# A change to a kernel

A Trainium2 kernel in raw Bass. Each change is traced through the code before it is run; then its result is given, and at the end why.

## The inputs

From the reference program:

~~~python
kernel_name = 'mk_recurrent_d1_jaxref_r8_7c90e2'
_drawn_inputs = setup_inputs
def setup_inputs(seed: int=0):
    np.random.seed(seed)
    _w = jnp.asarray
    def _L0_attn_setup():
        import jax, jax.numpy as jnp
        import numpy as np
        D_MODEL = 256
        NUM_HEADS = 16
        HEAD_DIM = D_MODEL // NUM_HEADS
        SCALE = HEAD_DIM ** (-0.5)
        ALPHA = 1.0
        key = jax.random.key(seed)
        ks = jax.random.split(key, 9)
        B, T = (2, 256)
        s = 0.02
        w = lambda k: jax.random.normal(k, (D_MODEL, D_MODEL), jnp.float32) * s
        b = lambda k: jax.random.normal(k, (D_MODEL,), jnp.float32) * s
        return {'x': jax.random.normal(ks[0], (B, T, D_MODEL), jnp.float32), 'q_w': w(ks[1]), 'q_b': b(ks[2]), 'k_w': w(ks[3]), 'k_b': b(ks[4]), 'v_w': w(ks[5]), 'v_b': b(ks[6]), 'o_w': w(ks[7]), 'o_b': b(ks[8])}
    _L0_attn_in = _L0_attn_setup()
    def _L0_ffn_setup():
        import jax, jax.numpy as jnp
        import numpy as np
        NUM_EXPERTS = 8
        HIDDEN = 256
        INTER = 256
        TOP_K = 2
        key = jax.random.key(seed)
        ks = jax.random.split(key, 7)
        hidden_states = jax.random.normal(ks[0], (4, 256, HIDDEN), dtype=jnp.float32)
        gate_w = jax.random.normal(ks[1], (HIDDEN, NUM_EXPERTS), dtype=jnp.float32) * 0.02
        fc1_w = jax.random.normal(ks[2], (NUM_EXPERTS, HIDDEN, INTER), dtype=jnp.float32) * 0.02
        fc1_b = jnp.zeros((NUM_EXPERTS, INTER), dtype=jnp.float32)
        fc2_w = jax.random.normal(ks[3], (NUM_EXPERTS, INTER, HIDDEN), dtype=jnp.float32) * 0.02
        fc2_b = jnp.zeros((NUM_EXPERTS, HIDDEN), dtype=jnp.float32)
        alpha = jax.random.normal(ks[4], (NUM_EXPERTS,), dtype=jnp.float32)
        return {'hidden_states': hidden_states, 'gate_w': gate_w, 'fc1_w': fc1_w, 'fc1_b': fc1_b, 'fc2_w': fc2_w, 'fc2_b': fc2_b, 'alpha': alpha}
    _L0_ffn_in = _L0_ffn_setup()
    _d = {'L0_attn_x': _L0_attn_in['x'], 'L0_attn_q_w': _L0_attn_in['q_w'], 'L0_attn_q_b': _L0_attn_in['q_b'], 'L0_attn_k_w': _L0_attn_in['k_w'], 'L0_attn_k_b': _L0_attn_in['k_b'], 'L0_attn_v_w': _L0_attn_in['v_w'], 'L0_attn_v_b': _L0_attn_in['v_b'], 'L0_attn_o_w': _L0_attn_in['o_w'], 'L0_attn_o_b': _L0_attn_in['o_b'], 'L0_ffn_gate_w': _L0_ffn_in['gate_w'], 'L0_ffn_fc1_w': _L0_ffn_in['fc1_w'], 'L0_ffn_fc1_b': _L0_ffn_in['fc1_b'], 'L0_ffn_fc2_w': _L0_ffn_in['fc2_w'], 'L0_ffn_fc2_b': _L0_ffn_in['fc2_b'], 'L0_ffn_alpha': _L0_ffn_in['alpha']}
    _x0 = _d['L0_attn_x']
    _d['L0_attn_x'] = jax.random.normal(jax.random.fold_in(jax.random.key(seed), 1), (4, 1024, 256), dtype=_x0.dtype)
    del _x0
    return _d
def setup_inputs(seed=0):
    import zlib
    import numpy as np
    out = dict(_drawn_inputs(seed))
    spreads = {'L0_ffn_fc1_b': (0.0, 0.8), 'L0_ffn_fc2_b': (0.0, 0.8)}
    factors = {'L0_attn_q_w': 8.0,
     'L0_attn_q_b': 8.0,
     'L0_attn_k_w': 8.0,
     'L0_attn_k_b': 8.0,
     'L0_attn_v_w': 8.0,
     'L0_attn_v_b': 8.0,
     'L0_attn_o_w': 8.0,
     'L0_attn_o_b': 8.0,
     'L0_ffn_gate_w': 8.0,
     'L0_ffn_fc1_w': 8.0,
     'L0_ffn_fc2_w': 8.0,
     'L0_ffn_alpha': 8.0}
    for name, (base, spread) in spreads.items():
        noise = np.random.default_rng([zlib.crc32(name.encode()), seed]).standard_normal(out[name].shape)
        drawn = base * np.exp(spread * noise) if base else spread * noise
        out[name] = jnp.asarray(drawn.astype(out[name].dtype))
    for name, factor in factors.items():
        out[name] = (out[name] * factor).astype(out[name].dtype)
    return out
~~~

## The kernel

This version passes the check below. Parts that the changes do not touch are left out, as marked.

~~~python
import concourse.bass as bass
from concourse import mybir
from contextlib import ExitStack
fp32 = mybir.dt.float32
bf16 = mybir.dt.bfloat16
i32 = mybir.dt.int32
ALU = mybir.AluOpType
ACT = mybir.ActivationFunctionType
AX = mybir.AxisListType
P = 128
B, T, D = 4, 1024, 256
H, HD = 16, 16
E = 8
KT = D // P
TB = T // P
NT = B * TB
HQ = 4
NQ = B * H // HQ
QF = HQ * HD
SCALE = HD ** -0.5
EPS = 1e-5
NEG = -3.0e38
BANK = 512
K_PART = (0, 0, 1, 1, 0, 2)
Q_PART = (0, 1, 0, 1, 2, 0)
NSPLIT = 3
# ... lines 27 to 46 left out
SLOT = {(k, u): HQ * (k % 2) + ((u + 2) % HQ if k == 0 else u) for k, u, _ in UNITS}
NSLOT = 2 * HQ
BATCH_STEP = (10, 18, 26, 34, NU + 2)
EXTRA_ITEM = (6, 14, 30)
PIECE_BANKS = SCORE_BANKS = 3
assert len(BATCH_STEP) == NTY
COUNT_STEP = 7
EVACUATE = 5
# ... lines 55 to 60 stand in the diff
    items += [("piece", ahead + 1, i) for i in range(AHEAD_OF_MAXIMA)] + [("maxima", ahead, 0)]
# ... lines 62 to 68 stand in the diff
ROUNDS = 4
FIRST_TAIL = 1 + AUG * ROUNDS
LAST_ITEM = PRO + WIN * (NQ - 2) + len(stream(1, more=1))
SLOTS = (2 * B * T + E * (P - 1)) // P
SLOTS += -SLOTS % 8
CH = 4
STEP = 2 * CH
ST = 3
MOVES = (0, 3, 6, 8)
assert ROUNDS * MOVES[-1] == NT
PIECE = 2 * P
A_PIECES = KT * T // PIECE
# ... lines 81 to 87 stand in the diff
DEEP = 4
PAIRS = TB // 2
assert DEEP == PAIRS
def rnd_of(n, j):
    return n // CH if isinstance(n, int) else LOOP_ROUND[0] * (STEP // CH) + j // CH
# ... lines 93 to 123 left out
def attention_moe_kernel(nc, x, wqT, wkT, wvT, woT, qb, kb, vb, ob, gate, w1, b1, w2, b2, alpha,
# ... lines 125 to 128 left out
    with ctx:
        def sb(name, shape, dt=fp32):
            return ctx.enter_context(nc.sbuf_tensor(name, shape, dt))
        def sem(name):
            return ctx.enter_context(nc.semaphore(name))
        k_parts = nc.dram_tensor("k_parts", [NSPLIT, NQ * QF, T], bf16).ap()
        q_parts = nc.dram_tensor("q_parts", [NSPLIT, NQ * QF, T], bf16).ap()
        xn_dram = nc.dram_tensor("xn_dram", [B * T, D], fp32).ap()
        a_dram = nc.dram_tensor("a_dram", [B * D, T], fp32).ap()
# ... lines 138 to 144 stand in the diff
        a_f = a_dram.rearrange("(b k p) t -> p b k t", k=KT, p=P)
        y_t = y_dram[0:2 * B * T, :].rearrange("(t p k) d -> p t (k d)", p=P, k=2)
        wq_sb = sb("wq_sb", [P, KT, D])
        wk_sb = sb("wk_sb", [P, KT, D])
        wvg_sb = sb("wvg_sb", [P, KT, D + E])
        wo_sb = sb("wo_sb", [P, KT, D])
        qb_sb = sb("qb_sb", [P, KT])
        kb_sb = sb("kb_sb", [P, KT])
        kbs_sb = sb("kbs_sb", [P, KT])
# ... lines 154 to 165 left out
        logits = sb("logits", [P, NT, E])
        weight = sb("weight", [P, NT, 2])
        slot = sb("slot", [P, NT, 2], i32)
        tile_expert = sb("tile_expert", [P, SLOTS], i32)
        y_row_of = sb("y_row_of", [P, SLOTS], i32)
        y_row = sb("y_row", [P, NT, 2], i32)
        slot_now = sb("slot_now", [P, ST, 2], i32)
# ... lines 173 to 178 stand in the diff
        def cut(cols, dt=fp32):
            words = cols if dt == fp32 else cols // 2
            a = arena[:, at[0]:at[0] + words]
            at[0] += words
            assert at[0] <= ARENA
            return a if dt == fp32 else a.bitcast(dt)
        def cut_parts():
            return [cut(NSPLIT * BANK, bf16).rearrange("p (s t) -> p s t", s=NSPLIT) for _ in range(4)]
        parts = [cut_parts()]
# ... lines 188 to 191 left out
        xb = [cut(CT * D).rearrange("p (t d) -> p t d", d=D) for _ in range(CHUNKS)]
        xnb = [cut(CT * D).rearrange("p (t d) -> p t d", d=D) for _ in range(CHUNKS)]
        whole = [[cut(BANK) for _ in range(4)] for _ in range(CHUNKS)]
        at[0] = after_probs
        gat = [cut(NT * E).rearrange("p (t e) -> p t e", e=E) for _ in range(6)]
        ahead_in, of_tile = [cut(NT * E).rearrange("p (t e) -> p t e", e=E) for _ in range(2)]
        col = [cut(NT) for _ in range(8)]
        need = cut(E * NT).rearrange("p (e k) -> p e k", e=E)
# ... lines 200 to 205 stand in the diff
        upto_tile = gat[5]
        slot_f = cut(NT * 2).rearrange("p (t k) -> p t k", k=2)
        assert at[0] <= after_probs + 2 * CHUNKS * CT * D
        at[0] = 0
        probs = [cut(T) for _ in range(NSLOT)]
        assert at[0] == after_probs and HQ * T <= last_parts
        oT = cut(T)
# ... lines 213 to 231 left out
        aug = sb("aug", [P, 2 * AUG, HQ, T], bf16)
        k_aug = [aug[:, n, :, :] for n in range(AUG)]
        q_aug = [aug[:, AUG + n, :, :] for n in range(AUG)]
# ... lines 235 to 241 left out
        msplit = sb("msplit", [P, NSPLIT * TB * HQ], bf16)
        mT = sb("mT", [NSPLIT * TB * HQ, P], bf16)
        stats = sb("stats", [P, CHUNKS, CT, 6])
        mv = sb("mv", [P, CHUNKS, CT, 2])
# ... lines 246 to 251 stand in the diff
        def piece_bank(base, i):
            return bank(((base if isinstance(base, int) else PRO) + i) % PIECE_BANKS)
# ... lines 254 to 265 stand in the diff
        m_step = sem("m_step")
        passed = sem("passed")
# ... lines 268 to 274 stand in the diff
        ones_set = sem("ones_set"); vq_ready = sem("vq_ready")
        aug_in = [sem(f"aug_in{n}") for n in range(AUG)]
        piece_done = sem("piece_done"); piece_used = sem("piece_used")
        m_split = sem("m_split"); mT_ready = sem("mT_ready"); m_in = sem("m_in")
        s_done = sem("s_done"); exp_done = sem("exp_done")
        pv_done = sem("pv_done"); o_out = sem("o_out")
        o_stored = sem("o_stored"); sums_in = sem("sums_in"); inverse_ready = sem("inverse_ready")
        inverse_out = sem("inverse_out"); inverse_in = sem("inverse_in"); a_normed = sem("a_normed")
        y_rows_ready = sem("y_rows_ready"); xg_in = [sem(f"xg_in{n}") for n in range(CH)]
        t1_done = sem("t1_done"); xgT_out = sem("xgT_out"); l1_done = sem("l1_done"); h_out = sem("h_out")
        g_done = sem("g_done"); w1_ready = sem("w1_ready"); l2_done = sem("l2_done")
        y_out = sem("y_out"); y_stored = [sem(f"y_stored{n}") for n in range(CH)]
        x_all_in = sem("x_all_in"); a_in = [sem(f"a_in{b}") for b in range(B)]
        ya_in = [sem(f"ya_in{n}") for n in range(DEEP)]
        s_proj = sem("s_proj"); s_used = sem("s_used"); y_scaled = sem("y_scaled")
        gsum_done = sem("gsum_done"); silu_done = sem("silu_done"); sg_done = sem("sg_done")
        fin_done = sem("fin_done"); stored = sem("stored")
        SIDES = [(side, m) for side in range(2) for m in range(KT)]
        e_index = num_sb[:, 0:E]
# ... lines 294 to 300 left out
        y_row_f = num_sb[:, at_num:at_num + 2 * NT]
# ... lines 302 to 307 left out
        def many_zeros(n):
            return bass.AP(zeros[:, :].tensor, zeros[:, :].offset,
                           [list(zeros[:, :].ap[0]), [0, n], [1, D]])
        best, first, second, gap, gexp, where, norm, low = col
        block = ctx.enter_context(nc.Block())
        @block.sync
        def _(sp):
            for c in range(CHUNKS):
                sp.sem_inc(parts_out[c], 16 * 4)
                sp.sem_inc(xn_out[c], 16)
            sp.sem_inc(o_stored, 16 * 2 * HQ)
            def load_x_chunk(b, c):
                sp.dma_start(xb[c], x_t[:, bass.ds(TB * b + CT * c, CT), :]).then_inc(x_in[c], 16)
# ... lines 321 to 335 left out
            for n in range(AUG):
                sp.dma_start(k_aug[n][DATA_ROWS:SCORE_ROWS], k_rows).then_inc(consts_in, 16)
                sp.dma_start(q_aug[n][DATA_ROWS:ALL_ROWS], q_rows).then_inc(consts_in, 16)
            sp.dma_start(slot_dram, empty_rows).then_inc(table_out, 16)
# ... lines 340 to 346 stand in the diff
                    dst = (k_parts, q_parts)[side]
                    sp.dma_start(dst[:, bass.ds(b * D + m * P, P), c * BANK:(c + 1) * BANK].rearrange("s p t -> p s t"),
                                 parts[c][n]).then_inc(parts_out[c], 16)
                    if n == 2 and more == 0:
                        load_maxima(0, 0)
                    if n == 0 and more > 0:
# ... lines 353 to 367 stand in the diff
                    dst = k_aug[n][SCORE_ROWS + s:SCORE_ROWS + s + 1, :, :]
                    rows = mT[s * TB * HQ:(s + 1) * TB * HQ, :]
                    sp.dma_start(dst.rearrange("o h (t i) -> o (h t) i", t=TB), rows).then_inc(m_in, 16)
            def store_quad(q):
                sp.wait_ge(o_out, q + 2)
                for h in range(HQ):
                    row = 2 * HD * h
                    sp.dma_start(a_dram[bass.ds(QF * q + HD * h, HD), :], oT[row:row + HD, :]).then_inc(o_stored, 16)
# ... lines 376 to 386 left out
            def load_inverses(n, b):
# ... lines 388 to 390 left out
                per = P // HD
                for g in range(per):
                    row = inv_dram[KT * per * b + g:KT * per * b + g + 1, :]
                    sp.dma_start(inverse[HD * g:HD * (g + 1), :, :],
                                 bass.AP(row.tensor, row.offset, [[0, HD], [per * T, KT], [1, T]])
# ... lines 396 to 409 stand in the diff
                sp.wait_ge(parts_out[c], 16 * 4 * (B + 1))
            def window(q, n, also=lambda: None):
                if not isinstance(q, int) or q + 2 < NQ:
                    sp.wait_ge(s_done, NU * q + 1)
                    load_quad(q + 2, (n + 2) % AUG)
                if not isinstance(q, int) or q > 0:
# ... lines 416 to 420 left out
            with sp.Fori(0, ROUNDS) as t:
                for r in range(AUG):
                    window(AUG * t + r + 1, (r + 1) % AUG)
                    per = E // ROUNDS
                    if r < per:
                        for dst, src in ((w1_sb, w1), (w2_sb, w2)):
                            sp.dma_start(dst[:, bass.ds((per * t + r) * KT, KT), :],
                                         src[per * t + r, :, :].rearrange("(k p) n -> p k n", p=P)).then_inc(moe_w_in, 16)
                    else:
                        for dst, src in ((b1_sb, b1), (b2_sb, b2)):
                            sp.dma_start(dst[:, bass.ds(per * t, per), :],
                                         src[:, bass.ds(per * t, per), :]).then_inc(moe_w_in, 16)
# ... lines 433 to 444 left out
            sp.wait_ge(scattered, 16 * 4 * NT)
            def load_tile(n, j):
                sp.wait_ge(t1_done, n + 1)
                sp.dma_start(xg[j], xs_dram[bass.ts(n, P), :]).then_inc(xg_in[j], 16)
# ... lines 449 to 461 left out
            def load_x_pair(m):
                sp.dma_start(x_all[:, bass.ts(m, 2), :], x_t[:, bass.ts(m, 2), :]).then_inc(x_all_in, 16)
# ... lines 464 to 470 left out
            def load_y(m, j):
                sp.dma_start(ya[j].rearrange("p t k d -> p t (k d)"), y_t[:, bass.ts(m, 2), :]).then_inc(ya_in[j], 16)
            for j in range(CH):
                sp.wait_ge(y_stored[j], 16 * (SLOTS // CH))
            for j in range(PAIRS):
                load_y(j, j)
            def pair_of_tiles(t, j, last):
# ... lines 478 to 482 left out
                sp.dma_start(out_t[:, bass.ts(m, 2), :], x_all[:, bass.ts(m, 2), :]).then_inc(stored, 16)
# ... lines 484 to 488 left out
            sp.wait_ge(stored, 16 * NT // 2)
        @block.gpsimd
        def _(pool):
            pool.sem_inc(split_done, 8)
            pool.sem_inc(fin_done, DEEP)
            nc.gpsimd.memset(zeros[:, :], 0.0).then_inc(zeros_set, 1)
            for n in range(AUG):
# ... lines 496 to 508 stand in the diff
                for c in range(CHUNKS):
                    chunk(b, c)
            def take_v(q, n):
                nc.gpsimd.tensor_copy(v_q[n][:, :, :, 0:HD],
                                      v_all[:, q, :, :].rearrange("p t (h d) -> p t h d", d=HD)
# ... lines 514 to 517 left out
            pool.wait_ge(v_out, NT + 1)
            take_v(0, 0)
            step = [0]
            def after(ins):
                step[0] += 1
                ins.then_inc(route_step, 1)
                pool.wait_ge(route_step, step[0])
            def total(dst, src):
                n = src.shape[-1]
                while n > 2:
                    half = (n + 1) // 2
# ... lines 529 to 534 left out
            src, dst, by = gat[4], upto_tile, 1
            while by < NT:
                nc.gpsimd.tensor_copy(dst[:, 0:by, :], src[:, 0:by, :])
                after(nc.gpsimd.tensor_tensor(dst[:, by:, :], src[:, by:, :], src[:, 0:NT - by, :], ALU.add))
                src, dst, by = dst, src, 2 * by
            assert src is upto_tile
            pool.sem_inc(summed, 1)
# ... lines 542 to 554 left out
            pool.sem_inc(routed, 1)
            next_v(0, 0)
            def normalise(b, n):
                if n == 0:
                    pool.wait_ge(inverse_in, 16 * P // HD * (b + 1))
                    pool.wait_ge(a_in[b], 16)
                k, cols = n * PIECE // T, slice(n * PIECE % T, n * PIECE % T + PIECE)
                ins = nc.gpsimd.tensor_tensor(a_all[:, b, k, cols], a_all[:, b, k, cols], inverse[:, k, cols], ALU.mult)
                if n == A_PIECES - 1:
# ... lines 564 to 570 stand in the diff
                for r in range(AUG):
                    q = AUG * t + r + 1
                    first_tile, count = MOVES[-1] * t + MOVES[r], MOVES[r + 1] - MOVES[r]
                    now = bass.ds(first_tile, count)
                    pool.dma_start(x_move[:, 0:count, :], xn_t[:, now, :]).then_inc(x_moved, 16)
# ... lines 576 to 580 left out
                    pool.sem_inc(passed, 1)
                    for s in range(count):
                        for k in range(2):
                            nc.gpsimd.indirect_dma_start(
                                out=xs_dram, in_=x_move[:, s, :], in_offset=None,
                                out_offset=bass.IndirectOffsetOnAxis(ap=slot_now[:, s, k:k + 1], axis=0)
                                ).then_inc(scattered, 16)
                            nc.gpsimd.indirect_dma_start(
                                out=slot_dram, in_=y_row_now[:, s, k:k + 1], in_offset=None,
                                out_offset=bass.IndirectOffsetOnAxis(ap=slot_now[:, s, k:k + 1], axis=0)
                                ).then_inc(scattered, 16)
                    pool.wait_ge(scattered, 16 * 4 * first_tile + 16 * 4 * count)
                    pool.sem_inc(passed, 1)
# ... lines 594 to 601 left out
            def scatter_outputs(t, first):
                for j in range(CH):
                    if not first:
                        pool.wait_ge(y_stored[j], 16 * t)
                    nc.gpsimd.tensor_copy(y_rows[:, j:j + 1], y_row_of[:, bass.ds(CH * t + j, 1)]).then_inc(y_rows_ready, 1)
                    pool.wait_ge(y_rows_ready, CH * t + j + 1)
                    pool.sem_inc(passed, 1)
                    pool.wait_ge(y_out, CH * t + j + 3)
                    pool.sem_inc(passed, 1)
                    nc.gpsimd.indirect_dma_start(
                        out=y_dram, in_=ysb[j], in_offset=None,
                        out_offset=bass.IndirectOffsetOnAxis(ap=y_rows[:, j:j + 1], axis=0)).then_inc(y_stored[j], 16)
# ... lines 614 to 619 left out
            pool.wait_ge(x_all_in, 16 * NT // 2)
            with pool.Fori(0, B) as t:
                for j in range(PAIRS):
                    m = PAIRS * t + j
                    pool.wait_ge(sg_done, m + 1 + DEEP)
                    pool.sem_inc(passed, 1)
                    tokens = x_all[:, bass.ts(m, 2), :]
                    nc.gpsimd.tensor_tensor(tokens, tokens, so[j].rearrange("p (t d) -> p t d", d=D),
                                            ALU.add).then_inc(fin_done, 1)
        @block.scalar
        def _(act):
            act.sem_inc(proj_out, 2)
            act.sem_inc(exp_done, SCORE_BANKS)
            act.sem_inc(o_out, 1)
            act.sem_inc(xgT_out, 2)
            def roots(i):
                act.wait_ge(var_ready, i + 1)
                nc.scalar.activation(std[:, :], veps[:, :], ACT.Sqrt).then_inc(std_ready, 1)
# ... lines 638 to 670 stand in the diff
                act.wait_ge(o_stored, 16 * 2 * HQ * (q + 1))
                act.wait_ge(pv_done, NTY * q + NTY + 3)
                nc.scalar.activation(oT, bank(6, 2), ACT.Copy).then_inc(o_out, 1)
            def window(q, first=False):
                for i in range(NU):
                    k, u, unit = UNITS[i // 2]
                    half = slice(i % 2 * BANK, (i % 2 + 1) * BANK)
                    if first and k == 1 and u == 0 and i % 2 == 0:
                        act.wait_ge(parts_out[1], 16 * 4 * (B + 1))
# ... lines 680 to 686 left out
                    nc.scalar.activation(probs[SLOT[k, u]][:, half], score_bank(q, i), ACT.Exp).then_inc(exp_done, 1)
# ... lines 688 to 705 left out
            def x_evacuate(n, j):
                act.wait_ge(t1_done, n + 1 + CH)
                nc.scalar.activation(xgT[j % CH], bank(j % 2)[:, 0:D], ACT.Copy).then_inc(xgT_out, 1)
# ... lines 709 to 711 left out
            def take_weights(n, j):
                e = act.value_load(tile_expert[0:1, bass.ds(n, 1)], min_val=0, max_val=E - 1)
                if not isinstance(n, int) or n >= 2:
                    act.wait_ge(l1_done, n - 1)
                    act.sem_inc(passed, 1)
                nc.scalar.activation(w1_now[j % 2], w1_sb[:, bass.ds(e * KT, KT), :], ACT.Copy).then_inc(w1_ready, 1)
# ... lines 718 to 721 left out
            def scale_first(t, j):
# ... lines 723 to 725 left out
                act.sem_inc(passed, 1)
                for i in range(2):
                    ins = nc.scalar.activation(gsum[j][:, i * D:(i + 1) * D], ya[j][:, i, 0, :], ACT.Identity,
                                               scale=weight[:, bass.ds(2 * m + i, 1), 0])
# ... lines 730 to 735 left out
        def _(dve):
            dve.sem_inc(v_out, 1)
            dve.sem_inc(piece_used, PIECE_BANKS)
            dve.sem_inc(h_out, 2)
            dve.sem_inc(y_out, 2)
            dve.sem_inc(s_used, DEEP)
            dve.sem_inc(sg_done, DEEP)
            def statistics(i, b, c):
                dve.wait_ge(x_in[c], 16 * b + 16)
                if not isinstance(i, int) or i >= CHUNKS:
                    dve.wait_ge(xn_ready, i - 1)
# ... lines 747 to 778 stand in the diff
                nc.vector.tensor_tensor(v_all[:, bass.ts(b, HQ), at_, :],
# ... lines 780 to 794 stand in the diff
                        inverse_roots(i + 2, c)
            mparts = [msplit[:, s * TB * HQ:(s + 1) * TB * HQ].rearrange("p (h t) -> p h t", t=TB)
                      for s in range(NSPLIT)]
            def reduce_piece(s, banks, piece):
                dve.wait_ge(piece_done, s + 1)
                ib, lo, h, heads, width = PIECES[piece]
                src = banks[:, 0:heads * width].rearrange("p (h j) -> p h j", h=heads)
                col_ = ib if lo + width == P * (ib + 1) else TB // 2 + ib
                nc.vector.tensor_reduce(mxa[:, h:h + heads, col_], src, AX.X, ALU.max).then_inc(piece_used, 1)
            def split_maxima(q, s):
# ... lines 805 to 810 left out
                nc.vector.tensor_tensor(mrest[:, :, :], mxa[:, :, 0:TB], mparts[0], ALU.subtract).then_inc(m_step, 1)
# ... lines 812 to 814 left out
                nc.vector.tensor_tensor(mparts[2], mrest[:, :, :], mparts[1], ALU.subtract).then_inc(m_split, 1)
            def take_maxima(q, s, banks):
# ... lines 817 to 821 left out
                dve.sem_inc(piece_used, 1)
            def invert_sums(n, lo, hi):
                dve.wait_ge(sums_in, 16 * n + 16)
                nc.vector.reciprocal(sums[:, lo:hi, :], sums[:, lo:hi, :]).then_inc(inverse_ready, 1)
            def follow_item(q, base, i, item):
                what, d, piece = item
                s, banks = base + i, piece_bank(base, i)
                if what == "maxima":
                    take_maxima(q + d, s, banks)
                else:
                    if piece == 0 and i > 0:
                        dve.wait_ge(m_split, q + d)
# ... lines 834 to 849 stand in the diff
                    for _ in range(items_at(i, n)):
                        s, item = next(ahead_of_windows)
                        follow_item(0, 0, s, item)
                return after_step
            for b in range(PLAIN, B):
                for c in range(CHUNKS):
                    chunk(b, c, (B - b) * CHUNKS - c - 1, next_items(CHUNKS * (b - PLAIN) + c))
            dve.wait_ge(consts_in, 16 * NCONST)
            step = [0]
            def after(ins):
                step[0] += 1
                ins.then_inc(gate_step, 1)
                dve.wait_ge(gate_step, step[0])
            dve.wait_ge(v_out, NT + 1)
            for c in range(CHUNKS):
                dve.wait_ge(xn_out[c], 16 * (B + 1))
# ... lines 866 to 875 left out
            nc.vector.tensor_tensor(gap, second, best, ALU.subtract).then_inc(gap_ready, 1)
            after(nc.vector.tensor_tensor(picked_b[:, :, :], gat[1], gat[3], ALU.add))
            dve.sem_inc(picked, 1)
            def place_experts():
# ... lines 880 to 883 left out
                dve.sem_inc(shares_ready, 1)
                dve.wait_ge(summed, 1)
                after(nc.vector.tensor_tensor(need, spread(upto_tile[:, NT - 1, :], NT), over(multiples, E), ALU.is_gt))
                after(nc.vector.tensor_reduce(tiles, need, AX.X, ALU.add))
                after(nc.vector.tensor_tensor(ahead, over(tiles, E), is_ahead, ALU.mult))
                after(nc.vector.tensor_reduce(base, ahead, AX.X, ALU.add))
                after(nc.vector.tensor_tensor(upto, base, tiles, ALU.add))
                after(nc.vector.tensor_scalar(base, base, float(P), None, ALU.mult))
                after(nc.vector.tensor_tensor(full, spread(tile_index, E - 1), over(upto[:, 0:E - 1], SLOTS),
                                              ALU.is_ge))
# ... lines 894 to 903 stand in the diff
            follow(0, PRO, stream(1), first=True)
            with dve.Fori(0, ROUNDS) as t:
                for r in range(AUG):
                    q = AUG * t + r + 1
                    follow(q, PRO + WIN * q, stream(1))
            for q in range(FIRST_TAIL, NQ - 1):
                follow(q, PRO + WIN * q, stream(1, more=NQ - 1 - q))
            def h_evacuate(n, j):
                e = dve.value_load(tile_expert[0:1, bass.ds(n, 1)], min_val=0, max_val=E - 1)
                dve.wait_ge(l1_done, n + 1)
                nc.vector.tensor_tensor(hid[j % CH], bank(2 + j % 2)[:, 0:D], b1_sb[:, e, :], ALU.add).then_inc(h_out, 1)
            def y_evacuate(n, j):
# ... lines 916 to 921 left out
                nc.vector.tensor_tensor(ysb[j % CH], bank(6 + j % 2)[:, 0:D], b2_sb[:, e, :], ALU.add).then_inc(y_out, 1)
# ... lines 923 to 926 left out
            def add_second(t, j):
                m = PAIRS * t + j
                dve.wait_ge(y_scaled, m + 1)
                for i in range(2):
                    part = gsum[j][:, i * D:(i + 1) * D]
                    ins = nc.vector.scalar_tensor_tensor(part, ya[j][:, i, 1, :], weight[:, bass.ds(2 * m + i, 1), 1],
                                                         part, ALU.mult, ALU.add)
                ins.then_inc(gsum_done, 1)
            def product(t, j):
# ... lines 936 to 938 left out
                nc.vector.tensor_tensor(so[j].rearrange("p (t d) -> p t d", d=D),
                                        bank(j).rearrange("p (t d) -> p t d", d=D), over(ob_sb[:, :], 2),
                                        ALU.add).then_inc(s_used, 1)
                dve.wait_ge(s_used, m + 1 + DEEP)
                dve.wait_ge(silu_done, m + 1)
                nc.vector.tensor_tensor(so[j], so[j], gsum[j], ALU.mult).then_inc(sg_done, 1)
            in_turn(dve, add_second, product)
        @block.tensor
        def _(pe):
            pe.sem_inc(xpose_done, 2)
            pe.sem_inc(s_done, 1)
            pe.sem_inc(pv_done, 3)
            pe.sem_inc(t1_done, CH)
            def transposes(i, c, k):
                if not isinstance(i, int) or i > 0 or k > 0:
                    pe.wait_ge(xT_ready, 2 * i + k)
                pe.wait_ge(xn_ready, i + 1)
                for t in range(CT):
                    ins = nc.tensor.transpose(bank(6)[:, t * P:(t + 1) * P], xnb[c][:, t, k * P:(k + 1) * P], idf[:, :])
                ins.then_inc(xpose_done, 1)
            def project(i, c, n):
                side, m = SIDES[n]
                pe.wait_ge(xT_ready, 2 * i + 2)
                pe.wait_ge(proj_out, 4 * i + n + 1)
# ... lines 963 to 965 left out
                ins.then_inc(proj_done, 1)
# ... lines 967 to 972 left out
            def chunk(b, c, more=B * CHUNKS, item=lambda n: None):
                i = CHUNKS * b + c
                for n in range(4):
                    project(i, c, n)
                    item(2 * n)
                    if n == 2 and more > 0:
                        transposes(i + 1, 1 - c, 0)
                    values(i, c, n)
                    item(2 * n + 1)
                    if n == 2 and more > 0:
                        transposes(i + 1, 1 - c, 1)
            pe.wait_ge(ident_in, 16)
# ... lines 985 to 993 stand in the diff
                for h in range(heads):
                    out_ = banks[:, h * width:(h + 1) * width]
                    diagonal = lo + width == P * (ib + 1)
                    ins = nc.tensor.matmul(out_, k_aug[n][0:SCORE_ROWS, h0 + h, ib * P:(ib + 1) * P],
                                           q_aug[n][0:SCORE_ROWS, h0 + h, lo:lo + width], start=True, stop=not diagonal)
# ... lines 999 to 1006 left out
            def send(q, n, s, banks, item):
# ... lines 1008 to 1010 left out
                else:
                    if piece == 0:
                        pe.wait_ge(aug_in[(n + d) % AUG], 192 * filled(q + d) + 192)
# ... lines 1014 to 1083 left out
            def next_items(i):
                def after_step(n):
                    for _ in range(items_at(i, n)):
                        s, item = next(ahead_of_windows)
                        send(0, 0, s, piece_bank(s, 0), item)
                return after_step
            for b in range(PLAIN, B):
                for c in range(CHUNKS):
                    chunk(b, c, (B - b) * CHUNKS - c - 1, next_items(CHUNKS * (b - PLAIN) + c))
            pe.wait_ge(ones_set, AUG)
            window(0, 0, PRO, stream(1), first=True)
            with pe.Fori(0, ROUNDS) as t:
                in_loop[0] = t
                for r in range(AUG):
                    q = AUG * t + r + 1
                    window(q, (r + 1) % AUG, PRO + WIN * q, stream(1))
            for q in range(FIRST_TAIL, NQ):
                window(q, q % AUG, PRO + WIN * q, stream(1, more=NQ - 1 - q))
# ... lines 1102 to 1137 left out
            pe.wait_ge(y_out, SLOTS + 2)
# ... lines 1139 to 1148 left out
def kernel(**inputs):
# ... lines 1150 to 1152 left out
    def rows(n, m):
# ... lines 1154 to 1167 left out
    row = np.arange(P)[:, None]
# ... lines 1169 to 1207 left out
~~~

## The check

Each version is built for the chip and then run in the instruction-level simulator with its race detector on. The run must end, and the outputs must be finite and agree with the reference within bounds. A version can fail by a data race, a semaphore race, a deadlock, NaN or inf, wrong values, a read of memory that it has not written, or a refusal by the build. The simulator fills memory that was never written with NaN and refuses most reads of bytes that still belong to an earlier tile. The race detector takes semaphore waits and drains, with what follows from them, as order. Queue order serves between TensorE's matmuls and transposes, except in the row-tile case below; on another engine it does not order a compute instruction's write after an earlier compute instruction's read, whatever the distance. It also counts as data races, when nothing orders them, two engines on one PSUM bank and 32-partition quadrant, reads included; two matmuls from different row tiles of one tiling mode into one bank and quadrant; and two Pool instructions in which different Q7 cores both read or both write the same 16 partitions, the cores being counted from each operand's start partition. A wait on an engine's compute instruction covers its earlier compute instructions. Most reads of SBUF or PSUM bytes last written under another tensor's name are refused, padding included.

## Change 1, to the kernel above

~~~diff
--- before.py
+++ after.py
@@ -55,6 +55,7 @@
 AHEAD = 16
 AHEAD_OF_MAXIMA = 6
 EXPERTS_ITEM = 16
+PADS_ITEM = 24
 INVERT_ITEM = 4
 def stream(ahead, more=2):
     items = [("piece", ahead, i) for i in range(AHEAD if ahead else 0, NP)]
@@ -62,7 +63,7 @@
     items += [("piece", ahead + 1, i) for i in range(AHEAD_OF_MAXIMA, AHEAD)]
     return [item for item in items if item[1] <= more]
 PRO = len(stream(0))
-SKIP = 7
+SKIP = 12
 WIN = len(stream(1))
 assert WIN % PIECE_BANKS == 0 and NU % SCORE_BANKS == 0 and WIN == NU + len(EXTRA_ITEM)
 AUG = 3
@@ -81,7 +82,8 @@
 CT = BANK // P
 CHUNKS = 2
 assert CHUNKS * CT == TB
-PLAIN = 2
+PLAIN = 1
+ZERO_TILES = 8
 WEIGHTS = ("wk", "wq", "qb", "kb", "vb", "wv", "gate")
 CONSTS = ("idb", "mask", "maskT", "before", "num", "alpha", "wo", "ob")
 NCONST = len(CONSTS) + 2 * AUG
@@ -138,7 +140,7 @@
         sum_dram = nc.dram_tensor("sum_dram", [NQ * HQ, T], fp32).ap()
         inv_dram = nc.dram_tensor("inv_dram", [NQ * HQ, T], fp32).ap()
         slot_dram = nc.dram_tensor("slot_dram", [P * SLOTS, 1], i32).ap()
-        xs_dram = nc.dram_tensor("xs_dram", [SLOTS * P, D], fp32).ap()
+        xs_dram = nc.dram_tensor("xs_dram", [(SLOTS + E) * P, D], fp32).ap()
         y_dram = nc.dram_tensor("y_dram", [2 * B * T + SLOTS * P, D], fp32).ap()
         xn_t = xn_dram.rearrange("(t p) d -> p t d", p=P)
         xs_t = xs_dram.rearrange("(n p) d -> p n d", p=P)
@@ -173,6 +175,7 @@
         y_row_now = sb("y_row_now", [P, ST, 2], i32)
         y_rows = sb("y_rows", [P, CH], i32)
         zeros = sb("zeros", [P, D])
+        pad_slot = sb("pad_slot", [P, E], i32)
         ARENA = 16 * 1024
         arena = sb("arena", [P, ARENA])
         at = [0]
@@ -200,6 +203,7 @@
         ahead = cut(E * E).rearrange("p (e f) -> p e f", e=E)
         full = cut(SLOTS * (E - 1)).rearrange("p (n e) -> p n e", e=E - 1)
         some = [cut(E) for _ in range(3)]
+        pad_f, past = [cut(E) for _ in range(2)]
         expert_f = cut(SLOTS)
         picked_b = cut(NT * E, bf16).rearrange("p (t e) -> p t e", e=E)
         tiles, base, upto = some
@@ -246,6 +250,7 @@
         veps = sb("veps", [P, CT])
         std = sb("std", [P, CT])
         rstd = sb("rstd", [P, CHUNKS, CT])
+        shift = sb("shift", [P, CHUNKS, CT])
         ps = ctx.enter_context(nc.psum_tensor("ps", [P, 8 * BANK], fp32))
         def bank(n, k=1):
             return ps[:, n * BANK:(n + k) * BANK]
@@ -254,12 +259,12 @@
         def score_bank(q, i):
             return bank(i % 6) if is_last(q) else bank(PIECE_BANKS + i % SCORE_BANKS)
         ident_in = sem("ident_in"); weights_in = sem("weights_in"); consts_in = sem("consts_in")
-        bias_ready = sem("bias_ready")
+        bias_ready = sem("bias_ready"); wk_scaled = sem("wk_scaled")
         x_in = [sem(f"x_in{c}") for c in range(CHUNKS)]; rstd_ready = sem("rstd_ready")
         var_ready = sem("var_ready"); std_ready = sem("std_ready"); xn_ready = sem("xn_ready")
         xn_out = [sem(f"xn_out{c}") for c in range(CHUNKS)]
         xpose_done = sem("xpose_done"); xT_ready = sem("xT_ready")
-        proj_done = sem("proj_done"); proj_out = sem("proj_out"); split_done = sem("split_done")
+        proj_done = sem("proj_done"); first_done = sem("first_done"); proj_out = sem("proj_out"); split_done = sem("split_done")
         parts_out = [sem(f"parts_out{c}") for c in range(CHUNKS)]
         v_done = sem("v_done"); v_out = sem("v_out")
         ln_step = sem("ln_step"); split_step = sem("split_step"); gate_step = sem("gate_step")
@@ -268,7 +273,7 @@
         gap_ready = sem("gap_ready"); gexp_ready = sem("gexp_ready")
         picked = sem("picked"); counted = sem("counted"); counts_out = sem("counts_out"); shares_ready = sem("shares_ready")
         route_step = sem("route_step"); summed = sem("summed"); bases_ready = sem("bases_ready"); routed = sem("routed")
-        zeros_set = sem("zeros_set"); xs_zero = sem("xs_zero"); table_out = sem("table_out")
+        zeros_set = sem("zeros_set"); pads_ready = sem("pads_ready"); xs_zero = sem("xs_zero"); table_out = sem("table_out")
         rows_ready = sem("rows_ready"); x_moved = sem("x_moved"); scattered = sem("scattered")
         table_in = sem("table_in")
         moe_w_in = sem("moe_w_in")
@@ -340,7 +345,7 @@
             def store_normalised(i, b, c):
                 sp.wait_ge(xn_ready, i + 1)
                 sp.dma_start(xn_t[:, bass.ds(TB * b + CT * c, CT), :], xnb[c]).then_inc(xn_out[c], 16)
-            def chunk(b, c, more=B * CHUNKS):
+            def chunk(b, c, more):
                 i = CHUNKS * b + c
                 for n, (side, m) in enumerate(SIDES):
                     sp.wait_ge(split_done, 4 * i + n + 9)
@@ -353,15 +358,23 @@
                         store_normalised(i + 1, b + c, 1 - c)
                         if more > 2:
                             load_x_chunk(b + c + 1, 1 - c)
+                    if b == PLAIN:
+                        if c == 0 and n == 0:
+                            for half in range(CHUNKS):
+                                sp.wait_ge(parts_out[half], 16 * 4 * (PLAIN + 1))
+                        for g in range(3 * n, 3 * n + 3):
+                            load_rows(c, c, g)
             store_normalised(0, 0, 0)
             load_x_chunk(1, 0)
+            def load_rows(q, n, g):
+                rows = slice(HD * (g // 2), HD * (g // 2 + 1))
+                aug, src, part = ((k_aug, k_parts, K_PART), (q_aug, q_parts, Q_PART))[g % 2]
+                sp.dma_start(aug[n][rows, :, :],
+                             src[part[g // 2], bass.ts(q, QF), :].rearrange("(h d) t -> d h t", d=HD)
+                             ).then_inc(aug_in[n], 16)
             def load_quad(q, n):
-                for g in range(len(K_PART)):
-                    rows = slice(HD * g, HD * (g + 1))
-                    for aug, src, part in ((k_aug, k_parts, K_PART[g]), (q_aug, q_parts, Q_PART[g])):
-                        sp.dma_start(aug[n][rows, :, :],
-                                     src[part, bass.ts(q, QF), :].rearrange("(h d) t -> d h t", d=HD)
-                                     ).then_inc(aug_in[n], 16)
+                for g in range(2 * len(K_PART)):
+                    load_rows(q, n, g)
             def load_maxima(q, n):
                 sp.wait_ge(mT_ready, q + 1)
                 for s in range(NSPLIT):
@@ -396,14 +409,7 @@
                                  ).then_inc(inverse_in, 16)
             def load_a(b):
                 sp.dma_start(a_all[:, b, :, :], a_f[:, b, :, :]).then_inc(a_in[b], 16)
-            with sp.Fori(0, PLAIN) as b:
-                for c in range(CHUNKS):
-                    chunk(b, c)
-            for c in range(CHUNKS):
-                sp.wait_ge(parts_out[c], 16 * 4 * 2)
-            load_quad(0, 0)
-            load_quad(1, 1)
-            for b in range(PLAIN, B):
+            for b in range(B):
                 for c in range(CHUNKS):
                     chunk(b, c, (B - b) * CHUNKS - c - 1)
             for c in range(CHUNKS):
@@ -496,13 +502,12 @@
                 nc.gpsimd.memset(v_q[n][:, :, :, HD:2 * HD], 1.0).then_inc(ones_set, 1)
             def chunk(b, c):
                 i = CHUNKS * b + c
-                many = SLOTS // (B * CHUNKS)
-                pool.dma_start(xs_t[:, bass.ts(i, many), :], many_zeros(many)).then_inc(xs_zero, 16)
                 for n in range(4):
-                    pool.wait_ge(split_step, 8 * i + 2 * n + 2)
+                    pool.wait_ge(split_step, 4 * i + n + 1)
                     nc.gpsimd.tensor_tensor(parts[c][n][:, 2, :], whole[c][n], parts[c][n][:, 1, :],
                                             ALU.subtract).then_inc(split_done, 1)
             pool.wait_ge(zeros_set, 1)
+            pool.dma_start(xs_t[:, SLOTS - ZERO_TILES:SLOTS, :], many_zeros(ZERO_TILES)).then_inc(xs_zero, 16)
             pool.wait_ge(consts_in, 16 * NCONST)
             nc.gpsimd.tensor_copy(y_row[:, :, :], y_row_f.rearrange("p (t k) -> p t k", k=2)).then_inc(rows_ready, 1)
             with pool.Fori(0, B) as b:
@@ -564,7 +569,13 @@
                     ins.then_inc(a_normed, 1)
             for c in range(CHUNKS):
                 pool.wait_ge(xn_out[c], 16 * (B + 1))
-            pool.wait_ge(xs_zero, 16 * B * CHUNKS)
+            pool.wait_ge(xs_zero, 16)
+            pool.wait_ge(pads_ready, 1)
+            for e in range(E):
+                nc.gpsimd.indirect_dma_start(
+                    out=xs_dram, in_=zeros[:, :], in_offset=None,
+                    out_offset=bass.IndirectOffsetOnAxis(ap=pad_slot[:, e:e + 1], axis=0)).then_inc(xs_zero, 16)
+            pool.wait_ge(xs_zero, 16 + 16 * E)
             pool.wait_ge(table_out, 16)
             pool.wait_ge(rows_ready, 1)
             with pool.Fori(0, ROUNDS) as t:
@@ -638,33 +649,47 @@
             def take_transposed(i, c, k):
                 act.wait_ge(xpose_done, 2 * i + k + 3)
                 nc.scalar.activation(xnT[c][:, k, :], bank(6), ACT.Copy).then_inc(xT_ready, 1)
-            def chunk(b, c, more=B * CHUNKS):
+            def normalise(i, b, c):
+                act.wait_ge(rstd_ready, i + 1)
+                if i > 0:
+                    act.wait_ge(xpose_done, 2 * i)
+                act.wait_ge(xn_out[c], 16 * b + 16)
+                for t in range(CT):
+                    ins = nc.scalar.activation(xnb[c][:, t, :], xb[c][:, t, :], ACT.Identity,
+                                               bias=shift[:, c, t:t + 1], scale=rstd[:, c, t:t + 1])
+                ins.then_inc(xn_ready, 1)
+            def second_part(i, n):
+                act.wait_ge(proj_out, 4 * i + n + 3)
+                nc.scalar.activation(parts[i % CHUNKS][n][:, 1, :], whole[i % CHUNKS][n], ACT.Copy).then_inc(split_step, 1)
+            def chunk(b, c, more):
                 i = CHUNKS * b + c
                 act.wait_ge(parts_out[c], 64 * b + 64)
                 for n, (side, m) in enumerate(SIDES):
                     act.wait_ge(proj_done, 4 * i + n + 1)
-                    act.wait_ge(split_done, 4 * i + n + 1)
-                    bias = (kbs_sb, qb_sb)[side][:, m:m + 1]
-                    scale = (SCALE, 1.0)[side]
-                    nc.scalar.activation(whole[c][n], bank(4 + n % 2), ACT.Identity, bias=bias, scale=scale)
-                    nc.scalar.activation(parts[c][n][:, 0, :], bank(4 + n % 2), ACT.Identity, bias=bias,
-                                         scale=scale).then_inc(proj_out, 1)
+                    nc.scalar.activation(parts[c][n][:, 0, :], bank(4 + n % 2), ACT.Identity,
+                                         bias=(kbs_sb, qb_sb)[side][:, m:m + 1]).then_inc(first_done, 1)
+                    if n > 0:
+                        second_part(i, n - 1)
+                    elif i > 0:
+                        second_part(i - 1, 3)
+                    if n == 0 and more > 0:
+                        normalise(i + 1, b + c, 1 - c)
                     if n == 2 and more > 0:
                         for k in range(KT):
                             take_transposed(i + 1, 1 - c, k)
                         if more > 1:
                             roots(i + 2)
-            for i in range(CHUNKS):
-                roots(i)
+            roots(0)
+            normalise(0, 0, 0)
             for k in range(KT):
                 take_transposed(0, 0, k)
+            roots(1)
             act.wait_ge(weights_in, 16 * len(WEIGHTS))
             act.wait_ge(bias_ready, 1)
-            with act.Fori(0, B - 1) as b:
+            for b in range(B):
                 for c in range(CHUNKS):
-                    chunk(b, c)
-            for c in range(CHUNKS):
-                chunk(B - 1, c, CHUNKS - c - 1)
+                    chunk(b, c, (B - b) * CHUNKS - c - 1)
+            second_part(B * CHUNKS - 1, 3)
             act.wait_ge(parts_out[0], 16 * 4 * (B + 1))
             def evacuate(q):
                 act.wait_ge(routed, 1)
@@ -747,32 +772,25 @@
                 for t in range(CT):
                     ins = nc.vector.bn_stats(stats[:, c, t, :], xb[c][:, t, :])
                 ins.then_inc(ln_step, 1)
-                dve.wait_ge(ln_step, 2 * i + 1)
+                dve.wait_ge(ln_step, 3 * i + 1)
                 dve.sem_inc(passed, 1)
                 for t in range(CT):
                     ins = nc.vector.bn_aggr(mv[:, c, t, :], stats[:, c, t, :])
                 ins.then_inc(ln_step, 1)
-                dve.wait_ge(ln_step, 2 * i + 2)
+                dve.wait_ge(ln_step, 3 * i + 2)
                 nc.vector.tensor_scalar(veps[:, :], mv[:, c, :, 1], EPS, None, ALU.add).then_inc(var_ready, 1)
             def inverse_roots(i, c):
                 dve.wait_ge(std_ready, i + 1)
-                nc.vector.reciprocal(rstd[:, c, :], std[:, :]).then_inc(rstd_ready, 1)
-            def normalise(i, b, c):
-                dve.wait_ge(rstd_ready, i + 1)
-                if not isinstance(i, int) or i > 0:
-                    dve.wait_ge(xpose_done, 2 * i)
-                dve.wait_ge(xn_out[c], 16 * b + 16)
-                dve.sem_inc(passed, 1)
-                for t in range(CT):
-                    ins = nc.vector.tensor_scalar(xnb[c][:, t, :], xb[c][:, t, :], mv[:, c, t, 0:1],
-                                                  rstd[:, c, t:t + 1], ALU.subtract, ALU.mult)
-                ins.then_inc(xn_ready, 1)
-            def split(i, c, n):
-                dve.wait_ge(proj_out, 4 * i + n + 3)
-                nc.vector.tensor_tensor(whole[c][n], whole[c][n], parts[c][n][:, 0, :],
-                                        ALU.subtract).then_inc(split_step, 1)
-                dve.wait_ge(split_step, 8 * i + 2 * n + 1)
-                nc.vector.tensor_copy(parts[c][n][:, 1, :], whole[c][n]).then_inc(split_step, 1)
+                nc.vector.reciprocal(rstd[:, c, :], std[:, :]).then_inc(ln_step, 1)
+                dve.wait_ge(ln_step, 3 * i + 3)
+                nc.vector.scalar_tensor_tensor(shift[:, c, :], mv[:, c, :, 0], -1.0, rstd[:, c, :],
+                                               ALU.mult, ALU.mult).then_inc(rstd_ready, 1)
+            def rest(i, c, n):
+                side, m = SIDES[n]
+                dve.wait_ge(first_done, 4 * i + n + 1)
+                dve.wait_ge(split_done, 4 * i + n + 1)
+                nc.vector.scalar_tensor_tensor(whole[c][n], bank(4 + n % 2), (kbs_sb, qb_sb)[side][:, m:m + 1],
+                                               parts[c][n][:, 0, :], ALU.add, ALU.subtract).then_inc(proj_out, 1)
             def take_values(i, b, c, t):
                 dve.wait_ge(v_done, 4 * i + t + 1)
                 at_ = CT * c + t
@@ -780,15 +798,13 @@
                                         bank(7)[:, 0:D].rearrange("p (g f) -> p g f", f=QF),
                                         vb_sb[:, :].rearrange("p (g f) -> p g f", f=QF), ALU.add)
                 nc.vector.tensor_copy(logits[:, TB * b + at_, :], bank(7)[:, D:D + E]).then_inc(v_out, 1)
-            def chunk(b, c, more=B * CHUNKS, item=lambda n: None):
+            def chunk(b, c, more, item=lambda n: None):
                 i = CHUNKS * b + c
                 for n in range(4):
-                    split(i, c, n)
                     item(2 * n)
+                    rest(i, c, n)
+                    item(2 * n + 1)
                     take_values(i, b, c, n)
-                    item(2 * n + 1)
-                    if n == 0 and more > 0:
-                        normalise(i + 1, b + c, 1 - c)
                     if n == 1 and more > 1:
                         statistics(i + 2, b + 1, c)
                     if n == 3 and more > 1:
@@ -834,16 +850,16 @@
                     reduce_piece(s, banks, piece)
                     if piece == NP - 1:
                         split_maxima(q + d, s)
-            for c in range(CHUNKS):
-                statistics(c, 0, c)
-                inverse_roots(c, c)
-                if c == 0:
-                    normalise(0, 0, 0)
+            statistics(0, 0, 0)
+            inverse_roots(0, 0)
             dve.wait_ge(weights_in, 16 * len(WEIGHTS))
             nc.vector.tensor_scalar(kbs_sb[:, :], kb_sb[:, :], SCALE, None, ALU.mult).then_inc(bias_ready, 1)
-            with dve.Fori(0, PLAIN) as b:
+            nc.vector.tensor_scalar(wk_sb[:, :, :], wk_sb[:, :, :], SCALE, None, ALU.mult).then_inc(wk_scaled, 1)
+            statistics(1, 0, 1)
+            inverse_roots(1, 1)
+            for b in range(PLAIN):
                 for c in range(CHUNKS):
-                    chunk(b, c)
+                    chunk(b, c, (B - b) * CHUNKS - c - 1)
             ahead_of_windows = iter(list(enumerate(stream(0))))
             def next_items(i):
                 def after_step(n):
@@ -894,10 +910,24 @@
                 after(nc.vector.tensor_reduce(expert_f, full, AX.X, ALU.add))
                 after(nc.vector.tensor_copy(tile_expert[:, :], expert_f))
                 dve.sem_inc(bases_ready, 1)
+            def place_pads():
+                row = y_row_f[:, 0:1]
+                rows_of_all = bass.AP(row.tensor, row.offset, [list(row.ap[0]), [0, E]])
+                after(nc.vector.tensor_tensor(pad_f, base, upto_tile[:, NT - 1, :], ALU.add))
+                after(nc.vector.scalar_tensor_tensor(pad_f, rows_of_all, 0.5, pad_f, ALU.mult, ALU.add))
+                after(nc.vector.tensor_scalar(upto, upto, float(P), None, ALU.mult))
+                after(nc.vector.tensor_tensor(upto, pad_f, upto, ALU.is_ge))
+                after(nc.vector.tensor_scalar(past, e_index, float(P), float(SLOTS * P), ALU.mult, ALU.add))
+                after(nc.vector.scalar_tensor_tensor(past, rows_of_all, 0.5, past, ALU.mult, ALU.add))
+                after(nc.vector.tensor_tensor(past, past, upto, ALU.mult))
+                after(nc.vector.tensor_tensor(pad_f, pad_f, past, ALU.max))
+                nc.vector.tensor_copy(pad_slot[:, :], pad_f).then_inc(pads_ready, 1)
             def follow(q, base, items, first=False):
                 for i, item in enumerate(items):
                     if i == EXPERTS_ITEM and first:
                         place_experts()
+                    if i == PADS_ITEM and first:
+                        place_pads()
                     if i == INVERT_ITEM and isinstance(q, int) and q == NQ - 3:
                         invert_sums(0, 0, B - 1)
                     follow_item(q, base, i, item)
@@ -985,9 +1015,10 @@
             for k in range(KT):
                 transposes(0, 0, k)
             pe.wait_ge(weights_in, 16 * len(WEIGHTS))
-            with pe.Fori(0, PLAIN) as b:
+            pe.wait_ge(wk_scaled, 1)
+            for b in range(PLAIN):
                 for c in range(CHUNKS):
-                    chunk(b, c)
+                    chunk(b, c, (B - b) * CHUNKS - c - 1)
             def send_piece(n, s, banks, piece):
                 ib, lo, h0, heads, width = PIECES[piece]
                 pe.wait_ge(piece_used, s + 1)
~~~

### Trace

1. Hunks in order.
- `PADS_ITEM = 24`; `SKIP` 7 to 12; `PLAIN` 2 to 1; `ZERO_TILES = 8`.
- `xs_dram` gains `E` tiles. New SBUF `pad_slot`, `shift`; arena cuts `pad_f`, `past`. New semaphores `wk_scaled`, `first_done`, `pads_ready`.
- SP: static batches; `load_rows` spread over batch `PLAIN`.
- Pool: one zero DMA of 8 tiles, `split_step` counted by 4 per chunk, eight pad scatters.
- ACT: takes `normalise` and `second_part`; `proj_out` moves to DVE.
- DVE: `shift`, `rest`, scaled `wk_sb`, `place_pads`, changed item order.
- PE: static batches, waits `wk_scaled`.

2. Projection banks 4 and 5. ACT reads `bank(4 + n % 2)` and increments `first_done`. DVE `rest` waits `4*i + n + 1`, reads the same bank and increments `proj_out`. The two reads are therefore ordered. PE project j waits `proj_out` >= j+1; the start value is 2, so rests 0..j-2 are done, for j=2 rest 0 and for j=31 rest 29. Both readers of the bank precede the new write.
ACT's `sem_inc(proj_out, 2)` and DVE's increments come from two engines. The first DVE increment follows `first_done` 1, which follows ACT's start, so their order is fixed.

3. `whole` and `parts`. `rest(i,c,n)` overwrites `whole[c][n]`, last read by ACT and Pool for chunk i-2. It waits `split_done` >= 4i+n+1, with start 8: that includes Pool's split 4(i-2)+n. Pool itself waited for ACT's `split_step` at `4 * i + n + 1`, now one per split. `second_part` waits `proj_out` 4i+n+3, that is 2 plus 4i+n+1 rests. For the last split, `second_part(B * CHUNKS - 1, 3)` gives `split_step` 32, which Pool wants at i=7, n=3. Rewriting `parts` is covered by `parts_out[c]` at 64b+64.

4. Operands of `rest`: one PSUM tensor, one bf16 SBUF tensor and a `[P,1]` pointer, fp32 output in SBUF. The Trainium skill's PSUM page allows VectorE one tensor input from PSUM, so this is legal. Is `kbs_sb`, written by DVE, read by DVE without a wait? The chain is `bias_ready`, ACT's wait, `first_done`, DVE's wait. `wk_sb` times 0.25 is exact, and `bias` is already scaled, so dropping `scale` keeps K. PE waits `wk_scaled`.

5. Layer norm. `ln_step` gets 2 from statistics and 1 from the reciprocal: waits 1, 2, 3; then 4, 5, 6; for i=7, 22, 23, 24. `shift` = mean * -1 * rstd, and `Identity` gives x*rstd + shift. Can `statistics(j)` overwrite `mv` while `shift` of j-2 still reads it? It waits `xn_ready` >= j-1, which follows ACT's normalise(j-2), which follows `rstd_ready`. The same wait covers `rstd` and `shift`.
`std` is rewritten by `roots(j)` after `var_ready` j+1, an instruction issued after the reciprocal of j-1, and a wait covers earlier instructions. `xnb` for chunk 2 waits `xn_out[0]` 32 and `xpose_done` 4, so both its readers are past.

6. Could the new ACT order hang? In chunk i at n=0 ACT wants `rstd_ready` i+2. DVE produced it at chunk i-1, n=3, from `roots` at n=2. `roots(i+2)` wants statistics(i+2), whose input SP loaded in chunk i-1. At the start `roots(0)`, `normalise(0,0,0)`, the transposes and then `roots(1)` match DVE's order. SP at (i,3) needs `second_part(i,3)`, which ACT issues in chunk i+1, n=0, after waiting only on stores of chunk i-1, already issued. That advances.

7. Quad loads. At b=1, c=0, n=0 SP waits `parts_out[half]` >= 128, after it has issued a new store on `parts_out[0]`. Might that new store meet the threshold in place of an old one? The store waited for split (2,0), which descends from ACT's wait `parts_out[0]` >= 128, so the count was complete before the new increment. `parts_out[1]` has no new store yet. Each quad gets groups 0..11, 12*16 = 192, as PE expects.
Quad 0's last group needs split (2,3), thus PE project (3,0). The body of `items_at` is left out; if `SKIP` counts item slots, the first piece is at slot 12, chunk 3, n=2, which is later. `NP = WIN - 1`, so dozens of quad-0 pieces separate that from quad 1's first, whose load needs project (4,0). No cycle appears on that reading.

8. Item order. PE issues project n, item 2n, values n, item 2n+1. DVE now takes item 2n, rest n, item 2n+1, values n. PE's item 2n+1 does not await the taking of values n, and of the rests project n needs only those through rest n-2. The reversed pair has no circular wait. PE's first window reuses banks 4 and 5; its guarding wait is in omitted lines and cannot be settled here.

9. Padding rows. SLOTS = 72. Eight experts occupy between 64 and 71 tiles, so tiles 64..71 are zeroed and tiles below 64 always belong to an expert. `y_row_f[:, 0:1]` is 2p by the `(t p k)` layout, so half of it is p. `pad_f` = 128*base + count + p, with `base` already multiplied by P and `upto` still in tiles until scaled here. Where `pad_f >= upto`, `past` = 9216 + 128e + p, within 80*128 rows and larger than any `pad_f` (at most 9215). Otherwise `past` becomes 0 and `max` keeps the pad row. An expert needs at most 127 pads, so all are covered; the indices in one DMA are distinct.
The wait `xs_zero` 16 precedes the scatters and 16 + 128 follows them before the token moves. Each dependent DVE step goes through `after`.

10. Arena sum for the routing cuts: 1536 + 512 + 256 + 256 + 64 + 504 + 24 + 16 + 72 + 128 + 64 = 3432 words against 4096, so the assertion holds. `oT` covers the first 1024 words, while `upto_tile` starts at 1280. ACT's evacuation and `place_pads` thus share no bytes. `x_move` is filled only after `pads_ready`. Whether Pool's omitted routing lines write `upto_tile`, or read `upto`, after `bases_ready` is not visible; a write there would race with `place_pads`.

11. Does Pool's wait on `pads_ready` stall DVE? Item 24 of the first window precedes it, and `stream(1)` has 39 items if NU is 36, in any case beyond 34. Pool has done `next_v(0, 0)` and `routed` before the wait, so printed lines show no dependence back on Pool.

12. Weighing: every printed count, operand and index agrees. The riskiest new access is DVE's late read of `upto_tile` and `base` in `place_pads`; the printed `pads_ready` wait closes it against the later DMAs, while the omitted routing lines leave some doubt. The second is DVE's read of banks 4 and 5, closed within the projections by `proj_out`. The forecast is that the version passes.

Verdict before the run: it passes the check (chance of passing: 73 in 100).

### Result

The version failed with a data race.

~~~text
PsumBankConflict: PSUM bank conflict (core 0): PE WRITE(ps) and the earlier DVE READ(ps) both use PSUM bank 5, partitions 0-31, and nothing orders them: the earlier instruction is DVE instruction #243 and engine PE is only synchronized with DVE instructions through #242.
Prior Instruction I-3911 : DVE TensorScalarPtr wait:S[split_done]>=32 out=[dt.float32@arena_set+15872:[[16384, 128], [1, 512]]] in=[dt.float32@ps_set+2560:[[4096, 128], [1, 512]], dt.float32@qb_sb_set+1:[[2, 128], [1, 1]], dt.bfloat16@arena_set+14848:[[32768, 128], [1, 512]]] op0=AluOpType.add reverse0=False op1=AluOpType.subtract reverse1=False apply_transpose=False is_tensor_scalar_addr=False is_scalar_tensor_tensor=True is_tensor_tensor_scan=False negate_second_output=False  update:S[proj_out]++1
Current Instruction I-6529 :  PE Matmult wait:S[exp_done]>=3 out=[dt.float32@ps_set+2560:[[4096, 128], [1, 512]]] in=[dt.bfloat16@aug_set+1024:[[24576, 108], [1, 512]], dt.bfloat16@aug_set+13312:[[24576, 108], [1, 128]]] start_tensor_calc=True stop_tensor_calc=False tile_size=(128, 128) tile_position=(0, 0) 
~~~

## Trying a fix

PE's matmul into bank 5, `wait:S[exp_done]>=3`, is likely the third score write of `window(0, 0, ...)`; `exp_done` starts at 3. The earlier DVE read, `wait:S[split_done]>=32` with `qb_sb`, is `rest(7, 1, 3)`, instruction #243; PE is ordered only through #242. Before the change DVE ran `split(i, c, n)` ahead of `item(2 * n)`, so `piece_used` from the last chunk's items covered `proj_out`, and with it ACT's bank read. The change puts `item(2 * n)` before `rest`. `piece_used` starts at 3, so PE has likely counted only items before #243; no later projection waits on `proj_out`. PE must wait for all 32 `rest` reads: 2 + 32 = 34. One wait before the first window covers banks 4 and 5 and keeps the new order.

~~~diff
--- before.py
+++ after.py
@@ -1123,4 +1123,5 @@
                     chunk(b, c, (B - b) * CHUNKS - c - 1, next_items(CHUNKS * (b - PLAIN) + c))
             pe.wait_ge(ones_set, AUG)
+            pe.wait_ge(proj_out, 4 * B * CHUNKS + 2)
             window(0, 0, PRO, stream(1), first=True)
             with pe.Fori(0, ROUNDS) as t:
~~~

The wait counts ACT's 2 and all 32 DVE increments, so it orders both readers of banks 4 and 5 before the window. It cannot deadlock on printed lines: the last `rest` needs only projections and items PE has already sent. `take_values` now also follows `item(7)`, but `v_out` at NT + 1 gates DVE's `picked`, which likely gates the first write to bank 7. Omitted routing lines beside `place_pads` remain the main risk. Chance of passing: 78 in 100.

The patched version passed the check.

The pass confirms that the missing order was between the last `rest` reads and the first window; the patched version was not run on a chip. It cures the fault, and the change stays whole. That `piece_used` carried the old order is a guess at left-out lines. "needs only projections and items" is too narrow: the last `rest` also waits `first_done` from ACT and `split_done` from Pool.

## Why change 1 failed

The rule is from the Trainium skill's PSUM page: two engines on one bank and 32-partition quadrant need semaphore order, reads included. The starting 3 of `exp_done` comes from ACT's own `sem_inc` and says nothing about DVE.

Before the change ACT read this bank, and DVE's `split` waited for `proj_out` ahead of the item. Likely PE's `piece_used` waits then carried ACT's read. A chip has the same hazard: overlap raises `PSUM_COLLISION` and mostly gives wrong read data, and an early matmul could replace values not yet read.

The trace in hindsight. Step 8 went wrong. It named the place, "PE's first window reuses banks 4 and 5", but took a guard for granted with "its guarding wait is in omitted lines and cannot be settled here"; the message shows that nothing ordered the last bank-5 read. Step 12 then called the read "closed within the projections" and forecast a pass.

Step 2 already had half of it: for j=31 the wait covers rest 29, leaving rests 30 and 31. The printed `score_bank` gives bank 5 at i=2. The printed swap of `item(2 * n)` ahead of `rest` shows that the last chunk's item 6 no longer implies the last bank-5 read. Step 8 tested this swap only for a circular wait.

Step 6 was also inexact. Before `second_part(i, 3)` in chunk i+1, ACT waits not "only on stores of chunk i-1" but also on `proj_done` for projection (i+1, 0). This did not cause the fault, and the patched version ran to the end with that wait in it.

Step 10's doubt about `place_pads` did not show as a fault: the patched version keeps those lines and passes.

To carry over. When a change moves a PSUM read to another engine or past an item whose completion others await, count the last reads of that phase and find the wait that orders each before the next phase writes the bank. A free-bank semaphore's initial count does not order them.
